# A change to a kernel

A Trainium2 kernel in raw Bass. Each change is traced through the code before it is run; then its result is given, and at the end why.

## The inputs

From the reference program:

~~~python
kernel_name = 'mk_flamingo_gated_d2_seqx_r4_6a84ba'
~~~

The reference program's inputs, by name, type and shape:

~~~text
x: float32 [16, 128, 256]
ctx_1024: float32 [16, 128, 256]
mask_BxSxS2_ff1: float32 [16, 128, 128]
g_xattn: float32 [2]
g_ffn: float32 [2]
L0_xattn_igate_w: float32 [8, 768]
L0_xattn_igate_b: float32 [8]
L0_xattn_fgate_w: float32 [8, 768]
L0_xattn_fgate_b: float32 [8]
L0_xattn_ln_scale: float32 [256]
L0_ffn_router_w: float32 [8, 256]
L0_ffn_expert_bias: float32 [8]
L0_ffn_w1: float32 [8, 512, 256]
L0_ffn_w3: float32 [8, 512, 256]
L0_ffn_w2: float32 [8, 256, 512]
L0_ffn_sw1: float32 [2, 512, 256]
L0_ffn_sw3: float32 [2, 512, 256]
L0_ffn_sw2: float32 [2, 256, 512]
L1_xattn_Wq: float32 [256, 256]
L1_xattn_bq: float32 [256]
L1_xattn_Wk: float32 [256, 256]
L1_xattn_bk: float32 [256]
L1_xattn_Wv: float32 [256, 256]
L1_xattn_bv: float32 [256]
L1_ffn_router_w: float32 [16, 256]
L1_ffn_correction_bias: float32 [16]
L1_ffn_gate_w: float32 [16, 256, 64]
L1_ffn_up_w: float32 [16, 256, 64]
L1_ffn_down_w: float32 [16, 64, 256]
L1_ffn_shared_gate_w: float32 [512, 256]
L1_ffn_shared_up_w: float32 [512, 256]
L1_ffn_shared_down_w: float32 [256, 512]
~~~

## The kernel

This version passes the check below. Parts that the changes do not touch are left out, as marked.

~~~python
from contextlib import ExitStack
import math
import numpy as np
import concourse.bass as bass
from concourse import mybir
F32 = mybir.dt.float32
F32R = mybir.dt.float32r
U32 = mybir.dt.uint32
I32 = mybir.dt.int32
ALU = mybir.AluOpType
ACT = mybir.ActivationFunctionType
AX = mybir.AxisListType
ds = bass.ds
B, S, D = 16, 128, 256
KT = D // 128
T = B * S
CH = 4
NCH = B // CH
NH0, DH0 = 8, 32
NH1, DH1 = 16, 16
HID = 512
HT = HID // 128
# ... lines 23 to 30 left out
CELL_EPS = 1e-6
ROOT0 = math.sqrt(DH0)
# ... lines 33 to 40 left out
C_ID, C_PEN, C_BD0, C_PAR, C_REV, C_EPS, C_LNR, C_ONE, C_TRI, C_ONES, C_KEEP, C_STEP, C_TILE = C.values()
C_END = _cols
def norm_transpose(nc, tag, X, XNT, cst, XN=None, halves=None, beside=None,
                   products=None):
    half = CH // 2
    with ExitStack() as ctx:
        sb = lambda n, s, d=F32: ctx.enter_context(nc.sbuf_tensor(tag + n, s, d))
        sem = lambda n: ctx.enter_context(nc.semaphore(tag + n))
        stats = sb("stats", [128, B, 6])
        mean_var = sb("mean_var", [128, B, 2])
        std = sb("std", [128, B])
        rstd = sb("rstd", [128, B])
        shift = sb("shift", [128, B])
        xn = XN if XN is not None else sb("xn", [128, B, D])
        turned = [[ctx.enter_context(nc.psum_tensor(f"{tag}tp{p}{k}", [128, 512], F32)) for k in range(KT)]
                  for p in range(2)]
        var_ready, std_ready, rstd_ready = sem("var_ready"), sem("std_ready"), sem("rstd_ready")
        xn_dve, xn_act = sem("xn_dve"), sem("xn_act")
        turned_ready, hi_ready, turned_free = sem("turned_ready"), sem("hi_ready"), sem("turned_free")
        block = ctx.enter_context(nc.Block())
        if beside is not None:
            @block.sync
            def _(sp):
                beside.sync(sp)
            @block.gpsimd
            def _(pool):
                beside.pool(pool)
        @block.vector
        def _(dve):
            def finish(c):
                dve.wait_ge(std_ready, c + 1)
                dve.reciprocal(rstd[:, c * CH:(c + 1) * CH], std[:, c * CH:(c + 1) * CH])
                dve.drain()
                dve.scalar_tensor_tensor(shift[:, c * CH:(c + 1) * CH], mean_var[:, c * CH:(c + 1) * CH, 0], -1.0,
                                         rstd[:, c * CH:(c + 1) * CH], ALU.mult, ALU.mult).then_inc(rstd_ready, 1)
# ... lines 76 to 78 left out
                last.then_inc(xn_dve, 1)
# ... lines 80 to 85 left out
            for c in range(NCH + 1):
                if c < NCH:
# ... lines 88 to 92 left out
                    dve.drain().then_inc(var_ready, 1)
# ... lines 94 to 100 left out
        def _(pe):
            if products is not None:
                products.before(pe)
            for c in range(NCH + 1):
                if c < NCH:
                    pe.wait_ge(xn_dve, c + 1)
                    pe.wait_ge(xn_act, c + 1)
# ... lines 108 to 113 left out
                    last.then_inc(turned_ready, 1)
# ... lines 115 to 118 left out
        def _(act):
            def normalise(c):
                act.wait_ge(rstd_ready, c + 1)
                for s in range(c * CH + half, (c + 1) * CH):
                    last = act.activation(xn[:, s, :], X[:, s, :], ACT.Identity, bias=shift[:, s:s + 1],
                                          scale=rstd[:, s:s + 1])
                last.then_inc(xn_act, 1)
            def keep(c):
                act.wait_ge(turned_ready, c + 1)
                dst = XNT if halves is None else halves[0]
                for k in range(KT):
                    last = act.copy(dst[:, k, c * 512:(c + 1) * 512], turned[c % 2][k][:])
                last.then_inc(turned_free if halves is None else hi_ready, 1)
            for c in range(NCH + 2):
                if c < NCH:
                    act.wait_ge(var_ready, c + 1)
                    act.activation(std[:, c * CH:(c + 1) * CH], mean_var[:, c * CH:(c + 1) * CH, 1], ACT.Sqrt,
                                   bias=cst[:, C_EPS:C_EPS + 1]).then_inc(std_ready, 1)
                if 1 <= c <= NCH:
                    normalise(c - 1)
                if c >= 2:
                    keep(c - 2)
class RouterLogits:
    def __init__(self, logits, halves, rw, rw_ready):
        self.logits, self.halves, self.rw, self.rw_ready = logits, halves, rw, rw_ready
    def before(self, pe):
        pe.wait_ge(self.rw_ready, 1)
    def chunk(self, pe, c):
        E = self.rw.shape[3]
        hi, lo = self.halves
        for s in range(c * CH, (c + 1) * CH):
            at = 2 * s * E
            for k in range(KT):
                tokens = slice(s * 128, (s + 1) * 128)
                pe.matmul(self.logits[:, at:at + 2 * E], hi[:, k, tokens], self.rw[:, :, k, :],
# ... lines 154 to 218 stand in the diff
            ig, fg = gate_row[:, 0, :], gate_row[:, 1, :]
            dve.scalar_tensor_tensor(absf[:], fg, -1.0, fg, ALU.mult, ALU.max)
            dve.drain().then_inc(abs_ready, 1)
            dve.wait_ge(ln_ready, 1)
            dve.scalar_tensor_tensor(logf[:], fg, 0.0, lf[:], ALU.min, ALU.subtract)
            dve.drain()
            dve.tensor_tensor_scan(cs[:], ones[:], logf[:], 0.0, ALU.mult, ALU.add)
            dve.drain()
            dve.tensor_tensor(a_row[:], ig, cs[:], ALU.subtract)
            dve.drain()
            dve.tensor_tensor_scan(m_row[:], a_row[:], a_row[:], -3e38, ALU.max, ALU.max)
            dve.drain()
# ... lines 231 to 248 stand in the diff
        sem = lambda n: ctx.enter_context(nc.semaphore("c_" + n))
        two = lambda f, n, *a: [f(f"{n}{p}", *a) for p in range(2)]
        val = two(sb, "val", [128, CH, NH0, DH0])
        val1 = sb("valone", [128, B, NH0, DH0 + 1])
        mrow = two(sb, "mrow", [128, 2, KT, 4, 128])
        expo = two(sb, "expo", [128, 2, KT, 4, 128])
        dmat = two(sb, "dmat", [128, 2, KT, 4, 128])
        cmat = two(sb, "cmat", [128, 2, KT, 4, 128])
        den, den2, rden = (sb(n, [128, 2, NH0]) for n in ("den", "den2", "rden"))
        h = sb("h", [128, B, D])
# ... lines 259 to 262 left out
        score = ctx.enter_context(nc.psum_tensor("c_score", [128, 4 * 512], F32))
# ... lines 264 to 268 left out
        block = ctx.enter_context(nc.Block())
# ... lines 270 to 274 left out
        def _(sp):
            for i in range(PAIRS):
                wait(sp, expo_ready, i - 1)
                for q in range(2):
                    sp.dma_start(mrow[i % 2][:, q].rearrange("p k r t -> p (k r t)"),
                                 m_dram.rearrange("(b h) t -> b (h t)", b=B)[2 * i + q:2 * i + q + 1]
                                 .broadcast_to([128, NH0 * 128])).then_inc(m_loaded[i % 2], 16)
                if i < NCH:
                    wait(sp, v_ready, i - 1)
                    sp.dma_start(val[i % 2][:].rearrange("p s h d -> p s (h d)"),
                                 ctx_dram[i * CH:(i + 1) * CH].rearrange("s p d -> p s d")).then_inc(v_loaded[i % 2], 16)
# ... lines 286 to 291 stand in the diff
                pool.tensor_copy(val1[:, c * CH:(c + 1) * CH, :, 0:DH0].rearrange("p s h d -> p (s h) d"),
                                 val[c % 2][:].rearrange("p s h d -> p (s h) d"))
                pool.drain().then_inc(v_ready, 1)
        @block.tensor
        def _(pe):
            def scores(i):
                wait(pe, cmat_ready, i)
                for q in range(2):
                    tokens = slice((2 * i + q) * 128, (2 * i + q + 1) * 128)
                    for k in range(KT):
                        for r in range(4):
                            strip = slice(32 * r, 32 * r + 32)
                            at = r * 512 + (q * KT + k) * 128
                            last = pe.matmul(score[:, at:at + 128], ctxT_all[strip, k, tokens], XNT[strip, k, tokens],
                                             start=True, stop=True, skip_group_check=True)
# ... lines 307 to 324 left out
        def _(act):
            act.activation(g_tanh[:], g_in[:], ACT.Tanh).then_inc(tanh_ready, 1)
            for i in range(PAIRS):
                act.wait_ge(expo_ready, i + 1)
                wait(act, cmat_ready, i - 1)
                for q in range(2):
                    for k in range(KT):
                        for r in range(4):
                            at = (2 * i + q) * NH0 + 4 * k + r
                            last = act.activation(dmat[i % 2][:, q, k, r], expo[i % 2][:, q, k, r], ACT.Exp,
                                                  bias=AT[:, at:at + 1], scale=-1.0)
                last.then_inc(dmat_ready, 1)
            act.wait_ge(hvar_ready, 1)
            act.activation(hstd[:], hmv[:, :, 1], ACT.Sqrt, bias=cst[:, C_EPS:C_EPS + 1]).then_inc(hstd_ready, 1)
        @block.vector
        def _(dve):
            def exponents(i):
                dve.wait_ge(m_loaded[i % 2], 32 * (i // 2 + 1))
                wait(dve, dmat_ready, i - 1)
                dve.tensor_tensor(expo[i % 2][:].rearrange("p q k r t -> p (q k r) t"),
                                  mrow[i % 2][:].rearrange("p q k r t -> p (q k r) t"),
                                  cst[:, C_PEN:C_PEN + 128].rearrange("p (o t) -> p o t", o=1).broadcast_to([128, 16, 128]),
                                  ALU.add).then_inc(expo_ready, 1)
# ... lines 348 to 396 left out
def attention_feed_forward(nc, X, XNT, hi, ctxT_dram, mask_dram, w_dram, bq_dram, bv_dram, cst, tanh_col,
# ... lines 398 to 401 left out
    with ExitStack() as ctx:
        sb = lambda n, s, d=F32: ctx.enter_context(nc.sbuf_tensor("a_" + n, s, d))
        sem = lambda n: ctx.enter_context(nc.semaphore("a_" + n))
        pb = lambda n, k=1: ctx.enter_context(nc.psum_tensor("a_" + n, [128, 512 * k], F32))
# ... lines 406 to 418 left out
        stats, mean_var = sb("stats", [128, CH, 6]), sb("mean_var", [128, CH, 2])
        std, rstd, shift = (sb(n, [128, CH]) for n in ("std", "rstd", "shift"))
# ... lines 421 to 441 left out
        xn = sb("xn", [128, CH, D])
# ... lines 443 to 448 left out
        turned = two(pb, "turned")
        out_ps, proj = pb("out_ps"), pb("proj")
        w_loaded, ones_ready, bq4_ready = sem("w_loaded"), sem("ones_ready"), sem("bq4_ready")
        k_loaded, m_loaded = two(sem, "k_loaded"), two(sem, "m_loaded")
        proj_ready, q_kept, kv_kept, pen_ready = sem("proj_ready"), sem("q_kept"), sem("kv_kept"), sem("pen_ready")
        score_ready, score_free, max_ready, exp_ready = sem("score_ready"), sem("score_free"), sem("max_ready"), sem("exp_ready")
        turned_ready, prT_act, prT_dve, pv_ready = sem("turned_ready"), sem("prT_act"), sem("prT_dve"), sem("pv_ready")
# ... lines 456 to 459 left out
        var_ready, std_ready = sem("var_ready"), sem("std_ready")
        shift_ready, xn_dve, xn_act = sem("shift_ready"), sem("xn_dve"), sem("xn_act")
# ... lines 462 to 469 left out
        oT_ready, back_ready, o_ready, added = sem("oT_ready"), sem("back_ready"), sem("o_ready"), sem("added")
        block = ctx.enter_context(nc.Block())
        PARTS = 6
# ... lines 473 to 476 left out
        def wait_part_kept(eng, c, part):
# ... lines 478 to 481 left out
            if part < 2:
                eng.wait_ge(q_kept, 2 * c + part + 1)
            else:
                eng.wait_ge(kv_kept, 4 * c + part - 2 + 1)
# ... lines 486 to 503 left out
        def _(sp):
            sp.dma_start(w[:], w_dram.rearrange("w p k n -> p w k n")).then_inc(w_loaded, 16)
            sp.dma_start(bqk[:], bq_dram).then_inc(w_loaded, 16)
            sp.dma_start(bv[:], bv_dram.rearrange("(o n) -> o n", o=1).broadcast_to([128, D])).then_inc(w_loaded, 16)
# ... lines 508 to 611 left out
            def turn(s, g):
                n = 4 * s + g
                pe.wait_ge(exp_ready, n + 1)
                wait_prT(pe, s if g >= 2 else s - 1, (g + 2) % 4)
                for i in range(4):
                    last = pe.transpose(turned[n % 2][:, i * 128:(i + 1) * 128], pr[s % 2][:, g, i],
                                        cst[:, C_ID:C_ID + 128])
                last.then_inc(turned_ready, 1)
# ... lines 620 to 787 left out
            def normalise(c):
                act.wait_ge(shift_ready, c + 1)
                wait(act, xn_turned, 2 * c)
                for j in range(2, CH):
                    last = act.activation(xn[:, j, :], X[:, c * CH + j, :], ACT.Identity, bias=shift[:, j:j + 1],
                                          scale=rstd[:, j:j + 1])
                last.then_inc(xn_act, 1)
# ... lines 795 to 873 left out
            def keep(part):
                if part and 2 <= part[1] < 4:
                    keep_k(part[0], part[1] - 2)
                elif part and part[1] >= 4:
                    keep_v(part[0], part[1] - 4)
# ... lines 879 to 906 left out
            def statistics(c):
                dve.wait_ge(added, (c + 1) * CH)
                for j in range(CH):
                    dve.bn_stats(stats[:, j, :], X[:, c * CH + j, :])
                dve.drain()
                for j in range(CH):
                    dve.bn_aggr(mean_var[:, j, :], stats[:, j, :])
                dve.drain().then_inc(var_ready, 1)
# ... lines 915 to 1101 left out
def route0(nc, ps, bias_dram, cst, slots, slot_weight, tile_expert, tanh_col):
    with ExitStack() as ctx:
        sb = lambda n, s, d=F32: ctx.enter_context(nc.sbuf_tensor("r0_" + n, s, d))
        sem = lambda n: ctx.enter_context(nc.semaphore("r0_" + n))
# ... lines 1106 to 1115 left out
        loaded, diff_ready, exp_ready = sem("loaded"), sem("diff_ready"), sem("exp_ready")
        chosen_ready, counts_ready = sem("chosen_ready"), sem("counts_ready")
        block = ctx.enter_context(nc.Block())
        @block.sync
        def _(sp):
            sp.dma_start(eb[:], bias_dram.rearrange("(o n) -> o n", o=1).broadcast_to([128, E0])).then_inc(loaded, 16)
            sp.wait_ge(loaded, 16)
        @block.tensor
        def _(pe):
            pe.wait_ge(chosen_ready, 1)
            flat = chosen[:].rearrange("p e s -> p (e s)")
            pe.matmul(count_ps[:, 0:128], cst[:, C_TRI:C_TRI + 128], flat, start=True, stop=True)
            pe.matmul(count_ps[:, 128:256], cst[:, C_ONES:C_ONES + 128], flat, start=True, stop=True
                      ).then_inc(counts_ready, 1)
        @block.scalar
        def _(act):
            act.wait_ge(diff_ready, 1)
            act.activation(e2[:], w1[:], ACT.Exp).then_inc(exp_ready, 1)
# ... lines 1134 to 1204 left out
def routed_tiles(nc, W, w_dram, first_late, xg_dram, y_dram, tile_expert, cst):
    with ExitStack() as ctx:
        sb = lambda n, s, d=F32: ctx.enter_context(nc.sbuf_tensor("t_" + n, s, d))
        sem = lambda n: ctx.enter_context(nc.semaphore("t_" + n))
        pb = lambda n: ctx.enter_context(nc.psum_tensor("t_" + n, [128, 512], F32))
# ... lines 1210 to 1219 left out
        w_loaded = sem("w_loaded")
        x_loaded, y_stored = two(sem, "x_loaded"), two(sem, "y_stored")
# ... lines 1222 to 1225 left out
        block = ctx.enter_context(nc.Block())
# ... lines 1227 to 1240 left out
        def _(sp):
            def load(i, p, nth):
                wait(sp, xt_ready, i - 1)
                wait(sp, dest_ready, i - 1)
                sp.dma_start(x[p][:], xg_dram[ds(i * 128, 128), :]).then_inc(x_loaded[p], 16)
                if isinstance(i, int) and i == 0:
                    for e in range(first_late, E0):
                        sp.dma_start(W[:, e, :], w_dram[NSH0 + e]).then_inc(w_loaded, 16)
            over(sp, load)
        @block.gpsimd
        def _(pool):
            def send(i, p, nth):
                pool.wait_ge(y_ready, i + 1)
                pool.sem_inc(sent, 1)
                pool.indirect_dma_start(y_dram, bass.IndirectOffsetOnAxis(ap=dest[p][:].bitcast(U32), axis=0), y[p][:],
                                        None).then_inc(y_stored[p], 16)
            over(pool, send)
            for p in range(2):
                pool.wait_ge(y_stored[p], 16 * ((NT + 1 - p) // 2))
# ... lines 1260 to 1312 left out
        def _(act):
            def body(i, p, nth):
                act.wait_ge(gate_ready, i + 1)
                wait(act, hid_ready, i - 1)
                act.activation(act_g[p][:], gate[p][:], ACT.Silu).then_inc(silu_ready, 1)
                act.wait_ge(ht_ready, i + 1)
                wait(act, down_ready, i - 1)
                act.copy(hidT[p][:].rearrange("p h t -> p (h t)"), h_turned[:]).then_inc(hidT_ready, 1)
            over(act, body)
        @block.vector
        def _(dve):
            def keep_x(i, p):
# ... lines 1325 to 1327 left out
                dve.tensor_copy(next_dest[p][:], x[p][:, D:D + 1].bitcast(I32)).then_inc(dest_ready, 1)
# ... lines 1329 to 1345 left out
def combine(nc, X, y_dram, slot_weight):
    with ExitStack() as ctx:
        picked = ctx.enter_context(nc.sbuf_tensor("m_picked", [128, 2, B, D], F32))
        loaded = [[ctx.enter_context(nc.semaphore(f"m_loaded{c}{k}")) for k in range(2)] for c in range(NCH)]
        block = ctx.enter_context(nc.Block())
        @block.sync
        def _(sp):
            rows = y_dram[0:2 * T, :].rearrange("(k s p) d -> p k s d", k=2, s=B)
            for c in range(NCH):
                for k in range(2):
                    part = slice(c * CH, (c + 1) * CH)
                    sp.dma_start(picked[:, k, part, :], rows[:, k, part, :]).then_inc(loaded[c][k], 16)
        @block.vector
        def _(dve):
            for c in range(NCH):
                for k in range(2):
                    dve.wait_ge(loaded[c][k], 16)
                    for s in range(c * CH, (c + 1) * CH):
                        dve.scalar_tensor_tensor(X[:, s, :], picked[:, k, s, :], slot_weight[:, s, k:k + 1],
                                                 X[:, s, :], ALU.mult, ALU.add)
                    dve.drain()
class Split:
    def __init__(self, ctx, nc, tag, one):
        self.one = one
        self.jobs = []
        self.loaded = [ctx.enter_context(nc.semaphore(f"{tag}_loaded{p}")) for p in range(3)]
        self.done = ctx.enter_context(nc.semaphore(tag + "_done"))
    def add(self, src, raw, hi, lo, slot, nth, after):
        self.jobs.append((src, raw, hi, lo, slot, nth, after))
    def part(self, jobs):
        return SplitPart(self, jobs)
class SplitPart:
    def __init__(self, split, jobs):
        self.split, self.jobs = split, jobs
    def sync(self, sp):
        for n in self.jobs:
            src, raw, hi, lo, slot, nth, after = self.split.jobs[n]
            if after:
                sp.wait_ge(self.split.done, after)
            sp.dma_start(raw, src).then_inc(self.split.loaded[slot], 16)
    def pool(self, pool):
        for n in self.jobs:
            src, raw, hi, lo, slot, nth, after = self.split.jobs[n]
            pool.wait_ge(self.split.loaded[slot], 16 * nth)
            pool.tensor_tensor(hi, raw, self.split.one.broadcast_to([128, raw.shape[1]]), ALU.mult)
            pool.drain()
            pool.tensor_tensor(lo, raw, hi.bitcast(F32), ALU.subtract).then_inc(self.split.done, 1)
class BesideShared:
    def __init__(self, ctx, nc, XN, W, w_dram, first_late, under_tokens, xg_dram, slots, home, slots_blank):
        self.home, self.slots_blank = home, slots_blank
        self.XN, self.W, self.w_dram, self.first_late, self.under_tokens = XN, W, w_dram, first_late, under_tokens
        self.xg_dram, self.slots = xg_dram, slots
        self.scattered = ctx.enter_context(nc.semaphore("e_scattered"))
        self.w_loaded = ctx.enter_context(nc.semaphore("e_w_loaded"))
    def pool(self, pool):
        pool.wait_ge(self.slots_blank, 16)
        for k in range(2):
            if k > 0:
                pool.wait_ge(self.scattered, 16 * k * B)
            pool.tensor_copy(self.XN[:, :, D:D + 1].bitcast(I32), self.home[:, k, :].rearrange("p (s o) -> p s o", o=1))
            pool.drain()
            for s in range(B):
                pool.indirect_dma_start(self.xg_dram, bass.IndirectOffsetOnAxis(ap=self.slots[:, k, s:s + 1], axis=0),
                                        self.XN[:, s, :], None).then_inc(self.scattered, 16)
        pool.wait_ge(self.scattered, 16 * 2 * B)
    def sync(self, sp):
        for e in range(self.under_tokens, self.first_late):
            sp.dma_start(self.W[:, e, :], self.w_dram[NSH0 + e]).then_inc(self.w_loaded, 16)
        sp.wait_ge(self.scattered, 16 * 2 * B)
        for e in range(self.under_tokens):
            sp.dma_start(self.W[:, e, :], self.w_dram[NSH0 + e]).then_inc(self.w_loaded, 16)
        sp.wait_ge(self.w_loaded, 16 * self.first_late)
def feed_forward(nc, tag, X, halves, whi, wlo, tanh_col, comb_dram, plain, extra=None):
# ... lines 1419 to 1421 left out
    with ExitStack() as ctx:
        sb = lambda n, s, d=F32: ctx.enter_context(nc.sbuf_tensor(tag + n, s, d))
        sem = lambda n: ctx.enter_context(nc.semaphore(tag + n))
        pb = lambda n: ctx.enter_context(nc.psum_tensor(tag + n, [128, 512], F32))
# ... lines 1426 to 1440 left out
        block = ctx.enter_context(nc.Block())
# ... lines 1442 to 1447 left out
        if comb_dram is not None or extra is not None:
            @block.sync
            def _(sp):
                if comb_dram is not None:
                    with sp.Fori(0, NCH) as c:
                        for b in range(1, nblocks):
                            slot = b - 1
                            sp.wait_ge(cb_used[slot], c + 1)
                            for h in range(EPB // HT):
                                rows = comb_dram.rearrange("(b ht two) t -> b ht two t", b=nblocks - 1, two=2)[
# ... lines 1458 to 1462 left out
        if extra is not None:
            @block.gpsimd
            def _(pool):
                extra.pool(pool)
        @block.tensor
        def _(pe):
# ... lines 1469 to 1478 left out
            def down(c, par, n):
# ... lines 1480 to 1482 left out
                for part, h, ready in ((0, hhi, hhi_ready), (1, hlo, hlo_ready)):
                    pe.wait_ge(ready, c * U + n + 1)
                    for j in range(CH):
                        for w in ((whi, wlo) if part == 0 else (whi,)):
                            first = n == 0 and part == 0 and w is whi and j % 2 == 0
# ... lines 1488 to 1500 left out
        def _(act):
            def pair(c):
                for par in range(2):
                    for n in range(U):
                        q = n % 2
                        u = (c + par) * U + n
                        act.wait_ge(gu_ready, u + 1)
                        act.activation(act_g[q], gate[q][:], ACT.Silu).then_inc(silu_ready, 1)
                        act.wait_ge(hid_ready, u + 1)
                        act.wait_ge(h_used, u + 1)
                        act.copy(hhi[q][:], hid[q]).then_inc(hhi_ready, 1)
            over_pairs(act, pair)
        @block.vector
        def _(dve):
# ... lines 1515 to 1519 left out
            def unit(c, n):
# ... lines 1521 to 1537 left out
                dve.tensor_tensor(hlo[q][:], hid[q], hhi[q][:].bitcast(F32), ALU.subtract).then_inc(hlo_ready, 1)
            def finish(c, par):
                dve.wait_ge(h_used, (c + 1) * U + 2)
                for j in range(CH):
                    xs = X[:, ds(c * CH + j, 1), :].rearrange("p o d -> p (o d)")
                    last = dve.scalar_tensor_tensor(xs, y[par][j // 2][:, (j % 2) * D:(j % 2 + 1) * D], tanh_col, xs,
                                                    ALU.mult, ALU.add)
                last.then_inc(y_free, 1)
            def pair(c):
                for n in range(U):
                    unit(c, n)
                for n in range(U):
                    unit(c + 1, n)
                    if n == 1:
# ... lines 1552 to 1558 stand in the diff
    y_dram = nc.dram_tensor("outputs", (2 * T + NT * 128, D), F32, kind="Internal").ap()
    comb_dram = nc.dram_tensor("comb_rows", (NCH * E1 * CH, 128), F32, kind="Internal").ap()
    with ExitStack() as ctx:
        sb = lambda n, s, d=F32: ctx.enter_context(nc.sbuf_tensor(n, s, d))
        X = sb("X", [128, B, D])
        cst = sb("cst", [128, C_END])
        g_in = sb("g_in", [128, 4])
        g_tanh = sb("g_tanh", [128, 4])
        lns = sb("lns", [128, D])
        ln_tanh = sb("ln_tanh", [128, D])
# ... lines 1569 to 1611 stand in the diff
            slots = ctx1.enter_context(nc.sbuf_tensor("slots", [128, 2, B], U32))
            slot_weight = ctx1.enter_context(nc.sbuf_tensor("slot_weight", [128, B, 2], F32))
            tile_expert = ctx1.enter_context(nc.sbuf_tensor("tile_expert", [1, NT], I32))
            under_tokens, first_late = 2, E0 - 1
            raw = [W[:, first_late - 1 - p, :] for p in range(2)]
            head = W[:, 0:under_tokens, :].rearrange("p e n -> p (e n)")
            XN = head[:, 0:B * (D + 1)].rearrange("p (s d) -> p s d", s=B)
            with ExitStack() as ctx2:
                half_of = lambda n, s: [ctx2.enter_context(nc.sbuf_tensor(f"{n}{h}", s, F32R)) for h in ("hi", "lo")]
                halves = half_of("x0", [128, KT, T])
                shared = [half_of(f"sw{b}", [128, WN]) for b in range(NSH0)]
                rw_raw = ctx2.enter_context(nc.sbuf_tensor("rw0_raw", [128, KT * E0], F32))
                rw = ctx2.enter_context(nc.sbuf_tensor("rw0_halves", [128, 2, KT, E0], F32R))
                split = Split(ctx2, nc, "s0", cst[:, C_ONE:C_ONE + 1])
                split.add(rw0.rearrange("p k e -> p (k e)"), rw_raw[:], flat(rw[:, 0]), flat(rw[:, 1]), 2, 1, 0)
# ... lines 1627 to 1629 left out
                logits = logits_bank.enter_context(nc.psum_tensor("logits0", [128, 512], F32))
# ... lines 1631 to 1634 left out
                beside = BesideShared(ctx2, nc, XN, W, w0, first_late, under_tokens, xg_dram, slots, home, slots_blank)
# ... lines 1636 to 1639 left out
        with nc.sbuf_tensor("XNT1", [128, KT, T], F32) as XNT:
            pass
        with nc.sbuf_tensor("x1hi", [128, KT, T], F32R) as hi:
# ... lines 1643 to 1645 left out
def constants():
# ... lines 1647 to 1660 left out
    c[:, C_LNR] = math.log(ROOT0)
    return c
def kernel(**inputs):
    import numpy as _np
    import concourse.bacc as _bacc
    from concourse import mybir as _mybir
    from concourse.bass_utils import run_bass_kernel_spmd as _run
    a = {k: _np.asarray(v) for k, v in inputs.items()}
    def rows(m):
        return m.reshape(-1, 128, m.shape[-1]).transpose(1, 0, 2)
    def ffn_block(gate, up, down):
# ... lines 1672 to 1677 stand in the diff
    for b in range(NB1 - 1):
        e = slice(b * EPB, (b + 1) * EPB)
        w1.append(ffn_block(a["L1_ffn_gate_w"][e].transpose(1, 0, 2).reshape(D, HID),
                            a["L1_ffn_up_w"][e].transpose(1, 0, 2).reshape(D, HID),
                            a["L1_ffn_down_w"][e].reshape(HID, D)))
# ... lines 1683 to 1694 stand in the diff
    ]
    nc = _bacc.Bacc("TRN2", target_bir_lowering=False, num_devices=1)
    arrays, args = {}, []
    for name, v in feeds:
        v = _np.ascontiguousarray(v)
        arrays[f"in_{name}_dram"] = v
        args.append(nc.dram_tensor(f"in_{name}_dram", v.shape, _mybir.dt.from_np(v.dtype), kind="ExternalInput").ap())
    args.append(nc.dram_tensor("out_0_dram", (B, S, D), _mybir.dt.float32, kind="ExternalOutput").ap())
    program(nc, *args)
    r = _run(nc, [arrays], core_ids=[0])
    return r.results[0]["out_0_dram"]
~~~

## The check

Each version is built for the chip and then run in the instruction-level simulator with its race detector on. The run must end, and the outputs must be finite and agree with the reference within bounds. A version can fail by a data race, a semaphore race, a deadlock, NaN or inf, wrong values, a read of memory that it has not written, or a refusal by the build. The simulator fills memory that was never written with NaN and refuses most reads of bytes that still belong to an earlier tile.

## Change 1, to the kernel above

~~~diff
--- before.py
+++ after.py
@@ -154,65 +154,182 @@
                           start=(s == 0 and k == 0), stop=False, skip_group_check=True)
                 pe.matmul(self.logits[:, at:at + E], lo[:, k, tokens], self.rw[:, 0, k, :],
                           start=False, stop=(k == KT - 1), skip_group_check=True)
-class GateProducts:
-    def __init__(self, ctx, nc, gate_ps, XNT, ctxT, wg, loaded, blank, blank_ready, xg_dram, slots_blank):
-        self.blank, self.blank_ready, self.xg_dram, self.slots_blank = blank, blank_ready, xg_dram, slots_blank
-        self.gate_ps, self.XNT, self.ctxT, self.wg, self.loaded = gate_ps, XNT, ctxT, wg, loaded
-        self.w_ctx = ctx.enter_context(nc.sbuf_tensor("wg_ctx", [128, KT, 16], F32))
-        self.added = ctx.enter_context(nc.semaphore("wg_added"))
-    def sync(self, sp):
-        sp.wait_ge(self.blank_ready, 1)
-        sp.dma_start(self.xg_dram.rearrange("(i p) d -> p i d", p=128), self.blank[:]).then_inc(self.slots_blank, 16)
-    def pool(self, pool):
-        pool.wait_ge(self.loaded, 16 * 4)
-        pool.tensor_tensor(self.w_ctx[:], self.wg[:, KT:2 * KT], self.wg[:, 2 * KT:3 * KT], ALU.add
-                           ).then_inc(self.added, 1)
-    def products(self, pe, sequences, src, w, first, last):
-        for s in sequences:
-            for k in range(KT):
-                pe.matmul(self.gate_ps[:, s * 16:(s + 1) * 16], src[:, k, s * 128:(s + 1) * 128], w[:, k, :],
-                          start=(first and s == 0 and k == 0), stop=(last and k == KT - 1), skip_group_check=True)
-    def before(self, pe):
-        pe.wait_ge(self.added, 1)
-        self.products(pe, range(B), self.ctxT, self.w_ctx, True, False)
-    def chunk(self, pe, c):
-        self.products(pe, range(c * CH, (c + 1) * CH), self.XNT, self.wg, False, True)
-def gates(nc, gate_ps, cst, bg, AT, ET, m_dram):
+def front(nc, X, XNT, ctxT_all, cst, small, loads, wg, bg, blank, slot_home, xg_dram, AT, ET, m_dram, slots_blank):
+    half = CH // 2
     with ExitStack() as ctx:
         sb = lambda n, s, d=F32: ctx.enter_context(nc.sbuf_tensor("g_" + n, s, d))
-        sem = lambda n: ctx.enter_context(nc.semaphore("g_" + n))
+        numbers = []
+        def sem(n):
+            handle = ctx.enter_context(nc.semaphore("g_" + n))
+            numbers.append(handle.num)
+            return handle
+        pb = lambda n: ctx.enter_context(nc.psum_tensor("g_" + n, [128, 512], F32))
+        stats, mean_var = sb("stats", [128, B, 6]), sb("mean_var", [128, B, 2])
+        std, rstd, shift = (sb(n, [128, B]) for n in ("std", "rstd", "shift"))
+        xn = sb("xn", [128, B, D])
+        wg_sb, w_ctx, bg_sb = sb("wg_sb", [128, 3 * KT, 32]), sb("w_ctx", [128, KT, 32]), sb("bg_sb", [128, 1])
+        gateT = sb("gateT", [128, 512])
         gate_tok = sb("gate_tok", [128, 2, B, NH0])
         gate_row = sb("gate_row", [128, 2, 128])
         absf, ef, lf, logf, ones = (sb(n, [128, 128]) for n in ("absf", "ef", "lf", "logf", "ones"))
         cs, a_row, m_row, ml, e_row = (sb(n, [128, 128]) for n in ("cs", "a_row", "m_row", "ml", "e_row"))
-        row_ps = ctx.enter_context(nc.psum_tensor("g_row", [128, 512], F32))
-        tok_ps = ctx.enter_context(nc.psum_tensor("g_tok", [128, 512], F32))
-        tok_ready, row_ready = sem("tok_ready"), sem("row_ready")
-        abs_ready, ln_ready, max_ready, exp_ready = sem("abs_ready"), sem("ln_ready"), sem("max_ready"), sem("exp_ready")
-        back_ready, m_stored, act_chain = sem("back_ready"), sem("m_stored"), sem("act_chain")
+        turned = [[pb(f"tp{p}{k}") for k in range(KT)] for p in range(2)]
+        gate_ps, tok_ps, row_ps, back_ps = pb("gate_ps"), pb("tok_ps"), pb("row_ps"), pb("back_ps")
+        x_loaded, ctx_loaded = [sem(f"x_loaded{c}") for c in range(NCH)], sem("ctx_loaded")
+        cst_loaded, w_loaded, home_loaded, small_loaded = (sem("cst_loaded"), sem("w_loaded"), sem("home_loaded"),
+                                                           sem("small_loaded"))
+        blank_ready, w_added = sem("blank_ready"), sem("w_added")
+        var_ready, std_ready, shift_ready = sem("var_ready"), sem("std_ready"), sem("shift_ready")
+        xn_dve, xn_act, turned_ready, xnT_ready = sem("xn_dve"), sem("xn_act"), sem("turned_ready"), sem("xnT_ready")
+        gates_ready, gateT_ready, by_token, tok_ready, row_ready = (
+            sem("gates_ready"), sem("gateT_ready"), sem("by_token"), sem("tok_ready"), sem("row_ready"))
+        abs_ready, exp_done, ln_ready, max_ready, exp_ready = (
+            sem("abs_ready"), sem("exp_done"), sem("ln_ready"), sem("max_ready"), sem("exp_ready"))
+        back_ready, m_stored = sem("back_ready"), sem("m_stored")
+        assert sorted(numbers) == list(range(min(numbers), max(numbers) + 1))
         block = ctx.enter_context(nc.Block())
         @block.sync
         def _(sp):
+            x, ctxT, consts, slot_homes = loads
+            part = lambda c: slice(c * CH, (c + 1) * CH)
+            tokens = lambda c: slice(c * 512, (c + 1) * 512)
+            sp.dma_start(X[:, part(0), :], x[:, part(0), :]).then_inc(x_loaded[0], 16)
+            sp.dma_start(cst[:], consts).then_inc(cst_loaded, 16)
+            for c in range(1, NCH):
+                sp.dma_start(X[:, part(c), :], x[:, part(c), :]).then_inc(x_loaded[c], 16)
+            sp.dma_start(wg_sb[:], wg).then_inc(w_loaded, 16)
+            sp.dma_start(bg_sb[:], bg).then_inc(w_loaded, 16)
+            for c in range(NCH):
+                sp.dma_start(ctxT_all[:, :, tokens(c)], ctxT[:, :, tokens(c)]).then_inc(ctx_loaded, 16)
+            for dst, src in small:
+                sp.dma_start(dst, src).then_inc(small_loaded, 16)
+            sp.dma_start(slot_home[:], slot_homes).then_inc(home_loaded, 16)
+            sp.wait_ge(blank_ready, 1)
+            sp.wait_ge(ctx_loaded, 16 * NCH)
+            sp.dma_start(xg_dram.rearrange("(i p) d -> p i d", p=128), blank[:]).then_inc(slots_blank, 16)
             sp.wait_ge(max_ready, 1)
             sp.dma_start(m_dram, m_row[:]).then_inc(m_stored, 16)
+            sp.wait_ge(small_loaded, 16 * len(small))
             sp.wait_ge(m_stored, 16)
+        @block.gpsimd
+        def _(pool):
+            pool.wait_ge(w_loaded, 32)
+            pool.tensor_tensor(w_ctx[:], wg_sb[:, KT:2 * KT], wg_sb[:, 2 * KT:3 * KT], ALU.add).then_inc(w_added, 1)
+            pool.memset(blank[:], 0.0)
+            pool.wait_ge(home_loaded, 16)
+            pool.drain()
+            pool.tensor_copy(blank[:, :, D:D + 1].bitcast(I32), slot_home[:].rearrange("p (i o) -> p i o", o=1)
+                             ).then_inc(blank_ready, 1)
         @block.tensor
         def _(pe):
+            def turn(c):
+                pe.wait_ge(xn_dve, c + 1)
+                pe.wait_ge(xn_act, c + 1)
+                if c >= 2:
+                    pe.wait_ge(xnT_ready, c - 1)
+                for k in range(KT):
+                    for j in range(CH):
+                        last = pe.transpose(turned[c % 2][k][:, j * 128:(j + 1) * 128],
+                                            xn[:, c * CH + j, k * 128:(k + 1) * 128], cst[:, C_ID:C_ID + 128])
+                last.then_inc(turned_ready, 1)
+            def context_gates():
+                pe.wait_ge(w_added, 1)
+                pe.wait_ge(ctx_loaded, 16 * NCH)
+                for k in range(KT):
+                    for c in range(NCH):
+                        pe.matmul(gate_ps[32 * c:32 * c + 32, :], w_ctx[:, k], ctxT_all[:, k, c * 512:(c + 1) * 512],
+                                  start=(k == 0), stop=False, skip_group_check=True)
+            def token_gates(c):
+                pe.wait_ge(xnT_ready, c + 1)
+                for k in range(KT):
+                    last = pe.matmul(gate_ps[32 * c:32 * c + 32, :], wg_sb[:, k], XNT[:, k, c * 512:(c + 1) * 512],
+                                     start=False, stop=(k == KT - 1), skip_group_check=True)
+                last.then_inc(gates_ready, 1)
+            pe.wait_ge(cst_loaded, 16)
+            for c in range(NCH):
+                turn(c)
+            context_gates()
+            for c in range(NCH):
+                token_gates(c)
+            pe.wait_ge(gateT_ready, 1)
+            for j in range(CH):
+                last = pe.transpose(tok_ps[:, j * 128:(j + 1) * 128], gateT[:, j * 128:(j + 1) * 128],
+                                    cst[:, C_ID:C_ID + 128])
+            last.then_inc(by_token, 1)
             pe.wait_ge(tok_ready, 1)
             for g in range(2):
                 last = pe.transpose(row_ps[:, g * 128:(g + 1) * 128],
                                     gate_tok[:, g, :, :].rearrange("p s h -> p (s h)"), cst[:, C_ID:C_ID + 128])
             last.then_inc(row_ready, 1)
+            pe.wait_ge(max_ready, 1)
+            pe.transpose(back_ps[:, 0:128], a_row[:], cst[:, C_ID:C_ID + 128])
             pe.wait_ge(exp_ready, 1)
-            pe.transpose(tok_ps[:, 0:128], a_row[:], cst[:, C_ID:C_ID + 128])
-            pe.transpose(tok_ps[:, 128:256], e_row[:], cst[:, C_ID:C_ID + 128]).then_inc(back_ready, 1)
+            pe.transpose(back_ps[:, 128:256], e_row[:], cst[:, C_ID:C_ID + 128]).then_inc(back_ready, 1)
+        @block.scalar
+        def _(act):
+            def normalise(c):
+                act.wait_ge(shift_ready, c + 1)
+                for s in range(c * CH + half, (c + 1) * CH):
+                    last = act.activation(xn[:, s, :], X[:, s, :], ACT.Identity, bias=shift[:, s:s + 1],
+                                          scale=rstd[:, s:s + 1])
+                last.then_inc(xn_act, 1)
+            def keep(c):
+                act.wait_ge(turned_ready, c + 1)
+                for k in range(KT):
+                    last = act.copy(XNT[:, k, c * 512:(c + 1) * 512], turned[c % 2][k][:])
+                last.then_inc(xnT_ready, 1)
+            act.wait_ge(cst_loaded, 16)
+            for c in range(NCH + 2):
+                if c < NCH:
+                    act.wait_ge(var_ready, c + 1)
+                    act.activation(std[:, c * CH:(c + 1) * CH], mean_var[:, c * CH:(c + 1) * CH, 1], ACT.Sqrt,
+                                   bias=cst[:, C_EPS:C_EPS + 1]).then_inc(std_ready, 1)
+                if 1 <= c <= NCH:
+                    normalise(c - 1)
+                if c >= 2:
+                    keep(c - 2)
+            act.wait_ge(abs_ready, 1)
+            act.activation(ef[:], absf[:], ACT.Exp, scale=-1.0).then_inc(exp_done, 1)
+            act.wait_ge(exp_done, 1)
+            act.activation(lf[:], ef[:], ACT.Ln, bias=1.0).then_inc(ln_ready, 1)
+            act.wait_ge(max_ready, 1)
+            act.activation(e_row[:], ml[:], ACT.Exp, bias=cst[:, C_LNR:C_LNR + 1], scale=-1.0).then_inc(exp_ready, 1)
         @block.vector
         def _(dve):
+            def statistics(c):
+                dve.wait_ge(x_loaded[c], 16)
+                for s in range(c * CH, (c + 1) * CH):
+                    dve.bn_stats(stats[:, s, :], X[:, s, :])
+                dve.drain()
+                for s in range(c * CH, (c + 1) * CH):
+                    dve.bn_aggr(mean_var[:, s, :], stats[:, s, :])
+                dve.drain().then_inc(var_ready, 1)
+            def normalise(c):
+                part = slice(c * CH, (c + 1) * CH)
+                dve.wait_ge(std_ready, c + 1)
+                dve.reciprocal(rstd[:, part], std[:, part])
+                dve.drain()
+                dve.scalar_tensor_tensor(shift[:, part], mean_var[:, part, 0], -1.0, rstd[:, part], ALU.mult, ALU.mult
+                                         ).then_inc(shift_ready, 1)
+                for s in range(c * CH, c * CH + half):
+                    last = dve.tensor_scalar(xn[:, s, :], X[:, s, :], mean_var[:, s, 0:1], rstd[:, s:s + 1],
+                                             ALU.subtract, ALU.mult)
+                last.then_inc(xn_dve, 1)
             dve.memset(ones[:], 1.0)
-            dve.tensor_tensor(gate_tok[:].rearrange("p g s h -> p s g h"),
-                              gate_ps[:, 0:256].rearrange("p (s g h) -> p s g h", s=B, g=2),
-                              bg[:].rearrange("p (o g h) -> p o g h", o=1, g=2).broadcast_to([128, B, 2, NH0]),
-                              ALU.add).then_inc(tok_ready, 1)
+            for c in range(NCH + 1):
+                if c < NCH:
+                    statistics(c)
+                if c >= 1:
+                    normalise(c - 1)
+            dve.wait_ge(gates_ready, NCH)
+            dve.wait_ge(w_loaded, 32)
+            dve.tensor_scalar(gateT[:], gate_ps[:], bg_sb[:], None, ALU.add).then_inc(gateT_ready, 1)
+            dve.wait_ge(by_token, 1)
+            for g in range(2):
+                last = dve.tensor_copy(
+                    gate_tok[:, g].rearrange("p (c j) h -> p c j h", c=NCH),
+                    tok_ps[:].rearrange("p (j c n) -> p c j n", j=CH, c=NCH)[:, :, :, g * NH0:(g + 1) * NH0])
+            last.then_inc(tok_ready, 1)
             dve.wait_ge(row_ready, 1)
             dve.tensor_copy(gate_row[:].rearrange("p g t -> p (g t)"), row_ps[:, 0:256])
             dve.drain()
@@ -231,18 +348,11 @@
             dve.tensor_tensor(ml[:], cs[:], m_row[:], ALU.add)
             dve.drain().then_inc(max_ready, 1)
             dve.wait_ge(back_ready, 1)
-            dve.tensor_copy(AT, tok_ps[:, 0:128])
-            dve.tensor_scalar(ET, tok_ps[:, 128:256], CELL_EPS * ROOT0, None, ALU.add)
-        @block.scalar
-        def _(act):
-            act.wait_ge(abs_ready, 1)
-            act.activation(ef[:], absf[:], ACT.Exp, scale=-1.0).then_inc(act_chain, 1)
-            act.wait_ge(act_chain, 1)
-            act.activation(lf[:], ef[:], ACT.Ln, bias=1.0).then_inc(ln_ready, 1)
-            act.wait_ge(max_ready, 1)
-            act.activation(e_row[:], ml[:], ACT.Exp, bias=cst[:, C_LNR:C_LNR + 1], scale=-1.0).then_inc(exp_ready, 1)
+            dve.tensor_copy(AT, back_ps[:, 0:128])
+            dve.tensor_scalar(ET, back_ps[:, 128:256], CELL_EPS * ROOT0, None, ALU.add)
+    return range(min(numbers), max(numbers) + 1)
 def cell(nc, X, XNT, ctxT_all, ctx_dram, m_dram, cst, AT, ET, g_in, g_tanh, lns, ln_tanh,
-         slots_blank):
+         slots_blank, dead):
     PAIRS = B // 2
     with ExitStack() as ctx:
         sb = lambda n, s, d=F32: ctx.enter_context(nc.sbuf_tensor("c_" + n, s, d))
@@ -286,6 +396,7 @@
             sp.wait_ge(slots_blank, 16)
         @block.gpsimd
         def _(pool):
+            pool.sem_clear(dead)
             pool.memset(val1[:, :, :, DH0:DH0 + 1], 1.0)
             for c in range(NCH):
                 pool.wait_ge(v_loaded[c % 2], 16 * (c // 2 + 1))
@@ -1552,7 +1663,7 @@
                         finish(c, 0)
                 finish(c + 1, 1)
             over_pairs(dve, pair)
-def program(nc, x, ctx_in, ctxT, mask, consts, token_homes, slot_homes, g_xattn, g_ffn, wg, bg_i, bg_f, ln_scale, rw0, eb0, w0,
+def program(nc, x, ctx_in, ctxT, mask, consts, token_homes, slot_homes, g_xattn, g_ffn, wg, bg, ln_scale, rw0, eb0, w0,
             wqkv, bqk, bv, rw1, eb1, w1, out):
     m_dram = nc.dram_tensor("m_rows", (128, 128), F32, kind="Internal").ap()
     xg_dram = nc.dram_tensor("slot_tokens", (NT * 128, D + 1), F32, kind="Internal").ap()
@@ -1569,43 +1680,17 @@
         home = sb("home", [128, 2, B], I32)
         flat = lambda a: a.rearrange("p k e -> p (k e)")
         slots_blank = ctx.enter_context(nc.semaphore("p_slots_blank"))
-        home_loaded = ctx.enter_context(nc.semaphore("p_home_loaded"))
         ctx0 = ctx.enter_context(ExitStack())
         sb0 = lambda n, s, d=F32: ctx0.enter_context(nc.sbuf_tensor(n, s, d))
         XNT, AT, ET = sb0("XNT0", [128, KT, T]), sb0("AT", [128, 128]), sb0("ET", [128, 128])
-        ctxT_all, wg_sb, bg_sb = sb0("ctxT_all", [128, KT, T]), sb0("wg_sb", [128, 3 * KT, 16]), sb0("bg_sb", [128, 16])
+        ctxT_all = sb0("ctxT_all", [128, KT, T])
         blank, slot_home = sb0("blank", [128, NT, D + 1]), sb0("slot_home", [128, NT], I32)
-        blank_ready = ctx0.enter_context(nc.semaphore("p_blank_ready"))
-        gates_loaded = ctx0.enter_context(nc.semaphore("p_gates_loaded"))
-        with nc.semaphore("p_loaded") as loaded, nc.Block() as block:
-            @block.gpsimd
-            def _(pool):
-                pool.memset(blank[:], 0.0)
-                pool.wait_ge(home_loaded, 16)
-                pool.drain()
-                pool.tensor_copy(blank[:, :, D:D + 1].bitcast(I32), slot_home[:].rearrange("p (i o) -> p i o", o=1)
-                                 ).then_inc(blank_ready, 1)
-            @block.sync
-            def _(sp):
-                sp.dma_start(X[:], x.rearrange("b p d -> p b d")).then_inc(loaded, 16)
-                sp.dma_start(cst[:], consts).then_inc(loaded, 16)
-                row = lambda a, n: a.rearrange("(o n) -> o n", o=1).broadcast_to([128, n])
-                sp.dma_start(g_in[:, 0:2], row(g_xattn, 2)).then_inc(loaded, 16)
-                sp.dma_start(g_in[:, 2:4], row(g_ffn, 2)).then_inc(loaded, 16)
-                sp.dma_start(lns[:], row(ln_scale, D)).then_inc(loaded, 16)
-                sp.dma_start(wg_sb[:], wg).then_inc(gates_loaded, 16)
-                sp.dma_start(bg_sb[:, 0:8], row(bg_i, 8)).then_inc(gates_loaded, 16)
-                sp.dma_start(bg_sb[:, 8:16], row(bg_f, 8)).then_inc(gates_loaded, 16)
-                sp.dma_start(ctxT_all[:], ctxT).then_inc(gates_loaded, 16)
-                sp.dma_start(home[:], token_homes).then_inc(loaded, 16)
-                sp.dma_start(slot_home[:], slot_homes).then_inc(home_loaded, 16)
-                sp.wait_ge(loaded, 96)
-        with nc.psum_tensor("gates", [128, 512], F32) as gate_ps:
-            beside = GateProducts(ctx0, nc, gate_ps, XNT, ctxT_all, wg_sb, gates_loaded,
-                                  blank, blank_ready, xg_dram, slots_blank)
-            norm_transpose(nc, "n0_", X, XNT, cst, beside=beside, products=beside)
-            gates(nc, gate_ps, cst, bg_sb, AT[:], ET[:], m_dram)
-        cell(nc, X, XNT, ctxT_all, ctx_in, m_dram, cst, AT, ET, g_in, g_tanh, lns, ln_tanh, slots_blank)
+        row = lambda a, n: a.rearrange("(o n) -> o n", o=1).broadcast_to([128, n])
+        small = [(g_in[:, 0:2], row(g_xattn, 2)), (g_in[:, 2:4], row(g_ffn, 2)), (lns[:], row(ln_scale, D)),
+                 (home[:], token_homes)]
+        dead = front(nc, X, XNT, ctxT_all, cst, small, (x, ctxT, consts, slot_homes), wg, bg, blank, slot_home,
+                     xg_dram, AT[:], ET[:], m_dram, slots_blank)
+        cell(nc, X, XNT, ctxT_all, ctx_in, m_dram, cst, AT, ET, g_in, g_tanh, lns, ln_tanh, slots_blank, dead)
         ctx0.close()
         with ExitStack() as ctx1:
             W = ctx1.enter_context(nc.sbuf_tensor("W", [128, E0, WN], F32))
@@ -1672,6 +1757,8 @@
         return _np.concatenate([rows(m).reshape(128, -1) for m in (gate, up, down)], axis=1)
     ctx_in = a["ctx_1024"]
     gate_w = _np.concatenate([a["L0_xattn_igate_w"], a["L0_xattn_fgate_w"]], axis=0)
+    gate_b = _np.concatenate([a["L0_xattn_igate_b"], a["L0_xattn_fgate_b"]])
+    gate_b = _np.tile(_np.pad(gate_b, (0, 16)), NCH).reshape(128, 1)
     w0 = [ffn_block(a["L0_ffn_sw1"][i].T, a["L0_ffn_sw3"][i].T, a["L0_ffn_sw2"][i].T) for i in range(NSH0)]
     w0 += [ffn_block(a["L0_ffn_w1"][i].T, a["L0_ffn_w3"][i].T, a["L0_ffn_w2"][i].T) for i in range(E0)]
     w1 = [ffn_block(a["L1_ffn_shared_gate_w"].T, a["L1_ffn_shared_up_w"].T, a["L1_ffn_shared_down_w"].T)]
@@ -1683,12 +1770,12 @@
     wqkv = _np.stack([rows(a["L1_xattn_" + n].T) for n in ("Wq", "Wk", "Wv")])
     bqk = _np.stack([a["L1_xattn_" + n].reshape(KT, 128).T for n in ("bq", "bk")], axis=1)
     feeds = [
-        ("x", a["x"]), ("ctx_in", ctx_in), ("ctxT", rows(ctx_in.reshape(T, D).T)), ("mask", a["mask_BxSxS2_ff1"]),
+        ("x", a["x"].transpose(1, 0, 2)), ("ctx_in", ctx_in), ("ctxT", rows(ctx_in.reshape(T, D).T)), ("mask", a["mask_BxSxS2_ff1"]),
         ("consts", constants()),
         ("token_homes", _np.arange(2 * T, dtype=_np.int32).reshape(2, B, 128).transpose(2, 0, 1)),
         ("slot_homes", (2 * T + _np.arange(NT * 128, dtype=_np.int32)).reshape(NT, 128).T),
-        ("g_xattn", a["g_xattn"]), ("g_ffn", a["g_ffn"]), ("wg", rows(gate_w.T)),
-        ("bg_i", a["L0_xattn_igate_b"]), ("bg_f", a["L0_xattn_fgate_b"]), ("ln_scale", a["L0_xattn_ln_scale"]),
+        ("g_xattn", a["g_xattn"]), ("g_ffn", a["g_ffn"]), ("wg", _np.pad(rows(gate_w.T), ((0, 0), (0, 0), (0, 16)))),
+        ("bg", gate_b), ("ln_scale", a["L0_xattn_ln_scale"]),
         ("rw0", rows(a["L0_ffn_router_w"].T)), ("eb0", a["L0_ffn_expert_bias"]), ("w0", _np.stack(w0)),
         ("wqkv", wqkv), ("bqk", bqk), ("bv", a["L1_xattn_bv"]),
         ("rw1", rows(a["L1_ffn_router_w"].T)), ("eb1", a["L1_ffn_correction_bias"]), ("w1", _np.stack(w1)),
~~~

### Trace

1. Hunks in order.
- `GateProducts` and `gates` go. `front` takes their place, with 30 semaphores, tiles `stats`…`e_row`, and 8 PSUM tiles: `turned` 2x2, `gate_ps`, `tok_ps`, `row_ps`, `back_ps`.
- The tail now reads `back_ps`; `front` returns a range of semaphore numbers.
- `cell` takes `dead`, and Pool issues `pool.sem_clear(dead)` first.
- `program` drops the loading block, `norm_transpose` for phase 0, `home_loaded`, `blank_ready` and `gates_loaded`.
- The host pads `wg` to 32 columns, builds `bg` as [128,1], and transposes `x`.

2. PSUM space. Each tile is 512 fp32, one 2 KiB bank. 4 + 4 = 8 banks, exactly the 8 present. `logits0` is opened later, and the old `gates` bank is gone. It fits with nothing spare.

3. SBUF. `front` holds `xn` at 16384 bytes, ten 512-byte rows, 2048 for `gateT`, 1024 each for `gate_tok` and `gate_row`, about 1 KiB of weights, and small statistics. That is near 27 KiB. `cell` holds four pairs of 8 KiB tiles (64 KiB) plus `h` beside the same `XNT`, `ctxT_all` and `blank`, so `front` stays below `cell`.

4. Host shapes. `x.transpose(1,0,2)` is [128,16,256], and `x[:, part(c), :]` matches `X[:, part(c), :]`. `rows(gate_w.T)` is [128,6,16], padded to [128,6,32], equal to `wg_sb`. The bias is 16 values padded to 32, tiled 4 times, giving 128. The argument order of `program` and `feeds` agrees: `g_ffn, wg, bg, ln_scale`.

5. Loads and their waits. Could a partial DMA count satisfy a wait? `x_loaded[c]` has one DMA each. `w_loaded` has two and is waited at 32; `ctx_loaded` has four and is waited at 64; `small_loaded` has four and is waited at 64. Every shared count is waited only at its full sum. The removed `sp.wait_ge(loaded, 96)` covered X, `cst`, `g_in`, `lns` and `home`. DVE now waits per chunk of X, PE and ScalarE wait on `cst_loaded`, and SP's `small_loaded` wait covers the rest before the block ends. ScalarE reads X only after `shift_ready`, which DVE raises after its `x_loaded[c]` wait.

6. Pool. `w_ctx` is written after `w_loaded` 32 and `w_added` rides on that instruction. `memset(blank)`, the `home_loaded` wait, `drain`, then the int32 copy with `blank_ready`: the drain separates two writes of column D. SP stores `blank` after `blank_ready`. `cell` still does `sp.wait_ge(slots_blank, 16)` before `ctx0.close()` frees `blank`.

7. Normalise, c=0. DVE runs bn_stats, drain, bn_aggr, drain with `var_ready`=1. ScalarE writes `std`, `std_ready`=1. DVE does the reciprocal, drains, then writes `shift` with `shift_ready`=1. Its own `tensor_scalar` reads `mean_var` and `rstd`, both drained, and not `shift`. `ones` is read only after many drains.

8. Turn and keep: is there a cycle? turn(2) needs `xn_act`>=3 (ScalarE iteration 3) and `xnT_ready`>=1 (keep(0), iteration 2). turn(3) needs `xn_act`>=4, from iteration 4, and `xnT_ready`>=2, from iteration 3. keep(2) comes in iteration 4 after normalise(3) and waits `turned_ready`>=3; keep(3) is in iteration 5. ScalarE iteration 3 waits `var_ready` 4, which DVE raises after normalise(1); that needs `std_ready` 2 only. No cycle. Bank `turned[0]` is rewritten only after keep(0) has completed.

9. Gate products. `w_ctx[:, k]` is [128,32], so M=32, and the output is `gate_ps[32c:32c+32, :]`, 512 columns, one bank. Does a later `start` wipe a neighbour? The Trainium skill's PSUM page says `first_mm` clears the bank only over the 32-partition quadrants written. With k=0 the four starts hit four separate quadrants; k=1 and `token_gates` use `start=False` and accumulate. Start partitions 0, 32, 64, 96 are permitted column-tile positions. All contraction is over 128 rows, so no two row tiles meet. `wg_sb` reaches PE through `w_added`, which follows `w_loaded` 32. DVE reads `gate_ps` only at `gates_ready` 4, after PE's last write to that bank.

10. Index order. `gateT[32c+n, j*128+t]` holds gate n of sequence 4c+j. The transpose gives `tok_ps[t, j*128+32c+n]`. The view `(j c n) -> p c j n`, sliced at `g*8:(g+1)*8`, is [128,4,4,8], and the target splits s as `(c j)`. This equals the former `gate_tok`. The pad columns are written (zeros) and then skipped. `tensor_scalar` takes one PSUM input and a [128,1] SBUF scalar, which is legal on VectorE.

11. Tail. PE transposes `a_row` after `max_ready`, which rides on the drain following the writes of `a_row` and `ml`. `e_row` follows `exp_ready`. `back_ready` is on the second transpose; matmuls complete in program order, so both halves are in. DVE was idle on that bank. ScalarE waits `exp_done` between `ef` and `lf`.

12. `sem_clear(dead)`. Count: 4 + 1 + 4 + 2 + 3 + 4 + 5 + 5 + 2 = 30, allocated with nothing between, so the contiguity assert is plausible. Does the clear meet an outstanding increment? Every DMA semaphore of `front` is waited at its total inside the block, and `slots_blank` lies outside the range. Could `cell` own the same numbers? If the allocator gave them out at once, the clear would run beside SP's `m_loaded` increments: a semaphore race. The printed lines do not show the allocator. The former sequence (`norm_transpose`, `gates`, `cell`) shows no clear between phases, which would leave stale counts if numbers were reused at once. That fits fresh numbers being handed out first and freed ones only later, in which case the clear touches only dead numbers. This remains open but leans safe.

13. Weighing. No ordering gap, index fault or bank clash was found. The riskiest new access is the four-quadrant accumulation in `gate_ps`, closed by `start=(k == 0)` per quadrant and `dve.wait_ge(gates_ready, NCH)`. The residual risk is the clear in `cell`, which would be a semaphore race. The forecast is a pass.

Verdict before the run: it passes the check (chance of passing: 77 in 100).

### Result

The version passed the check. It also gave the right result on a Trainium2 chip.

## Why change 1 passed

A near version failed with a semaphore race:

~~~text
SemaphoreRace: DVE (I-207) waits for semaphore $101 g_x_loaded >= 16, which can be met by SP (I-52) (incremented it to 16) and also by SP (I-56) (incremented it to 64): on hardware the wait may pass after either.
~~~

From that version to this one (the hunks that bear on the fault; 5 others are left out):

~~~diff
--- before.py
+++ after.py
@@ -172,5 +176,5 @@
         turned = [[pb(f"tp{p}{k}") for k in range(KT)] for p in range(2)]
         gate_ps, tok_ps, row_ps, back_ps = pb("gate_ps"), pb("tok_ps"), pb("row_ps"), pb("back_ps")
-        x_loaded, ctx_loaded = sem("x_loaded"), sem("ctx_loaded")
+        x_loaded, ctx_loaded = [sem(f"x_loaded{c}") for c in range(NCH)], sem("ctx_loaded")
         cst_loaded, w_loaded, home_loaded, small_loaded = (sem("cst_loaded"), sem("w_loaded"), sem("home_loaded"),
                                                            sem("small_loaded"))
@@ -189,8 +194,8 @@
             part = lambda c: slice(c * CH, (c + 1) * CH)
             tokens = lambda c: slice(c * 512, (c + 1) * 512)
-            sp.dma_start(X[:, part(0), :], x[:, part(0), :]).then_inc(x_loaded, 16)
+            sp.dma_start(X[:, part(0), :], x[:, part(0), :]).then_inc(x_loaded[0], 16)
             sp.dma_start(cst[:], consts).then_inc(cst_loaded, 16)
             for c in range(1, NCH):
-                sp.dma_start(X[:, part(c), :], x[:, part(c), :]).then_inc(x_loaded, 16)
+                sp.dma_start(X[:, part(c), :], x[:, part(c), :]).then_inc(x_loaded[c], 16)
             sp.dma_start(wg_sb[:], wg).then_inc(w_loaded, 16)
             sp.dma_start(bg_sb[:], bg).then_inc(w_loaded, 16)
@@ -293,5 +298,5 @@
         def _(dve):
             def statistics(c):
-                dve.wait_ge(x_loaded, 16 * (c + 1))
+                dve.wait_ge(x_loaded[c], 16)
                 for s in range(c * CH, (c + 1) * CH):
                     dve.bn_stats(stats[:, s, :], X[:, s, :])
~~~

The easiest place to break is the chunked load of X. SP issues four X loads without waiting between them, and DVE starts `statistics(c)` after chunk c alone. This version gives each load its own semaphore, `.then_inc(x_loaded[c], 16)`, and `dve.wait_ge(x_loaded[c], 16)` asks for that load's full count. Only one DMA can meet each wait.

The near version put all four loads on one `x_loaded` and waited at `16 * (c + 1)`. The message names the first wait, `g_x_loaded >= 16`. SP's I-52 brings the count to 16, and I-56 brings it to 64, which is 4 x 16 and so likely the last X load. The rule is on the Trainium skill's DMA page, and the message agrees. A DMA's 16 increments come from engines that finish independently, and issue order is not completion order. When DMAs in flight share a semaphore, a later one's early increments can fill an earlier one's count. DVE could then run `bn_stats` on part of X that has not landed.

The other shared counts stay safe because they are waited only at their totals: `w_loaded` at 32, `ctx_loaded` at 16 x 4 = 64 and `small_loaded` at 16 x 4 = 64.

The trace in hindsight. The forecast was right. Step 5 decided it: "`x_loaded[c]` has one DMA each", and every shared count is waited at its full sum. That is the risk the near version's run shows, though step 13 named the `gate_ps` accumulation as the riskiest access instead. The recount gives 30 semaphores, 8 PSUM banks and about 27 KiB for `front`.

Step 12 rested on a guess about how freed semaphore numbers are handed out, since no printed line shows the allocator. The result settles that `pool.sem_clear(dead)` raised no semaphore race and that the contiguity assert held. It does not show why the clear is there.

To carry over. When one load is split into chunks that a consumer takes one by one, check that each chunk's DMA has its own semaphore, or that each later chunk's increments are ordered after the earlier chunk's wait or after the increments that this wait counts. A semaphore shared by DMAs with no such order between them is safe when waited at the total of all of them.
